# A change to a kernel

A Trainium2 kernel in raw Bass. Each change is traced through the code before it is run; then its result is given, and at the end why.

## The inputs

From the reference program:

~~~python
kernel_name = 'mk_xattn_ffn_d1_seqx_r2_4e8f8d'
~~~

The reference program's inputs, by name, type and shape:

~~~text
x: float32 [2, 2048, 512]
ctx_1024: float32 [2, 77, 512]
L0_xattn_Wq: float32 [512, 512]
L0_xattn_bq: float32 [512]
L0_xattn_Wk: float32 [512, 512]
L0_xattn_bk: float32 [512]
L0_xattn_Wv: float32 [512, 512]
L0_xattn_bv: float32 [512]
L0_xattn_Wo: float32 [512, 512]
L0_xattn_bo: float32 [512]
L0_ffn_clip_x: float32 [1]
L0_ffn_clip_down: float32 [1]
L0_ffn_w_gate: float32 [1408, 512]
L0_ffn_w_up: float32 [1408, 512]
L0_ffn_w_down: float32 [512, 1408]
~~~

## The kernel

This version passes the check below. Parts that the changes do not touch are left out, as marked.

~~~python
from contextlib import ExitStack
import concourse.bass as bass
from concourse import mybir
F32, F32R, BF16 = mybir.dt.float32, mybir.dt.float32r, mybir.dt.bfloat16
ALU, ACT, AX = mybir.AluOpType, mybir.ActivationFunctionType, mybir.AxisListType
P = 128
B, N, C = 2, 2048, 512
KEYS = 77
HEADS, HD = 16, 32
I = 1408
TILE = 512
TILES = B * N // TILE
SUBS = TILE // P
KT = C // P
GH = P // HD
GK = GH * KEYS
IT = I // P
SCALE = float(HD) ** -0.5
EPS = 1e-5
ROUND = 1.5 * 2.0 ** 23
QMAX = 127.0
REDUCE_MAX = bass.bass_isa.ReduceOp.max
SLOTS = 6
PIECES = [(0, 3), (3, 6), (6, 9), (9, IT)]
SECOND_HALF = [("Q", 0), ("T", 0), ("Q", 1), ("A", 0), ("T", 1), ("Q", 2), ("A", 1), ("T", 2), ("Q", 3), ("A", 2),
# ... lines 26 to 31 stand in the diff
    scores=2 * SUBS, row_max=2 * SUBS, neg_max=2 * SUBS, exps=2 * SUBS, row_sum=SUBS, inv_sum=2 * SUBS, probs=2 * SUBS,
    pT=2 * KT, pT_copy0=KT, pT_copy1=KT, attn=2 * KT, o_lead=KT, o_trail=KT, res_bias=1,
    o_proj=SUBS, x1=SUBS, ln2_stats=SUBS, ln2_mean=SUBS, ln2_keep=1, ln2_var=1, ln2_rstd=1, neg_mean=1,
    abs_dev=SUBS, ln2_max=SUBS, rstd_keep=1, dev_scaled=1,
    max_run=1, norm2=SUBS, magic2=1, int2=1, clip2=1, xq_T=2, xq_copy=2,
    gate_up=IT, silu=IT, h=IT, h_max=IT, h_run=1,
    magic3=len(PIECES), int3=len(PIECES), clip3=len(PIECES), down=SUBS, scaled=SUBS, summed=SUBS,
)
def build(nc, x, ctxT, WqT, WkT, WvT, WoT, bq, bk, bv, bo, clip_x, clip_down, w_gate, w_up, w_down, out):
    x1_dram = nc.dram_tensor("x1_dram", (TILES, P, SUBS, C), F32, kind="Internal").ap()
    h_dram = nc.dram_tensor("h_dram", (TILES - SLOTS, P, IT, TILE), F32, kind="Internal").ap()
# ... lines 43 to 46 left out
    with top:
        sems = {}
        def sem(name):
            if name not in sems:
                sems[name] = top.enter_context(nc.semaphore(name))
            return sems[name]
        def after(eng, step, t, k=None):
            if isinstance(t, int) and t < 0:
                return
            n = COUNT[step]
            eng.wait_ge(sem(step), n * t + (n if k is None else k + 1))
        def done(ins, step):
            ins.then_inc(sem(step), 1)
        def landed(eng, name, n):
            if isinstance(n, int) and n <= 0:
                return
            eng.wait_ge(sem(name), 16 * n)
        def sb(stack, name, shape, dt):
            return stack.enter_context(nc.sbuf_tensor(name, shape, dt))
# ... lines 66 to 68 left out
        ident_b = sb(top, "ident_b", [P, P], BF16)
        sgu = sb(top, "sgu", [P, 2 * IT], F32)
        sgu_x = sb(top, "sgu_x", [P, 2 * IT], F32)
        swd = sb(top, "swd", [P, KT], F32)
        mv2 = sb(top, "mv2", [P, TILES, SUBS, 2], F32)
        rstd2 = sb(top, "rstd2", [P, TILES, SUBS], F32)
        amax = sb(top, "amax", [P, 2, SUBS], F32)
# ... lines 76 to 78 left out
        ps = top.enter_context(nc.psum_tensor("ps", [P, 8, 512], F32))
# ... lines 80 to 82 left out
        res = sb(s1, "res", [P, 2, SUBS, C], F32)
        xT = sb(s1, "xT", [P, 2, KT, TILE], F32R)
        qT = sb(s1, "qT", [P, 2, KT, TILE], F32R)
        oT = sb(s1, "oT", [P, 2, KT, TILE], F32R)
# ... lines 87 to 91 left out
        pT = sb(s1, "pT", [KEYS, GH, TILE], F32)
        bo_b = sb(s1, "bo_b", [P, C], F32)
        dev = sb(s1, "dev", [P, 2, C], F32)
        neg_mean = sb(s1, "neg_mean", [P, SUBS], F32)
        stats = sb(s1, "stats", [P, SUBS, 6], F32)
        stats2 = sb(s1, "stats2", [P, SUBS, 6], F32)
# ... lines 98 to 100 left out
        mvt = sb(s1, "mvt", [P, SUBS, 2], F32)
        var2 = sb(s1, "var2", [P, SUBS], F32)
# ... lines 103 to 117 left out
        top.enter_context(s2)
        x1in = sb(s2, "x1in", [P, 2, SUBS, C], F32)
        hs = sb(s2, "hs", [P, SLOTS, IT, TILE], F32)
        xqT = sb(s2, "xqT", [P, 2, KT, TILE], BF16)
        xq = sb(s2, "xq", [P, SUBS, C], BF16)
        sg = sb(s2, "sg", [P, 2, TILE], F32)
        hst = sb(s2, "hst", [P, 2, TILE], F32)
# ... lines 125 to 131 stand in the diff
        wk_raw, wv_raw = xin[:, 0, :, :], xin[:, 1, :, :]
        NGU, NW = 2 * IT, 2 * IT + KT
        BATCHES = [(s * IT + a, min(4, IT - a)) for s in range(2) for a in range(0, IT, 4)]
        D_STAGE = [pr[:, :, :].rearrange("p s n -> p (s n)")[:, r * I:(r + 1) * I] for r in range(KT - 1)]
        D_STAGE.append(res[:, 1, :, :].rearrange("p s c -> p (s c)")[:, KT * B * KEYS:KT * B * KEYS + I])
        block = top.enter_context(nc.Block())
        def pairs(eng, body):
            body(0, True, False)
            with eng.Fori(1, TILES // 2 - 1) as i:
                body(i, False, False)
            body(TILES // 2 - 1, False, True)
        def pick(ap, i):
            if isinstance(i, int):
                return ap[i]
            return ap[bass.ds(i, 1)].squeeze(0)
        def number(eng, t):
# ... lines 148 to 153 stand in the diff
        GU_AGO = [next(d for d in range(1, 2 * IT) if GU_BANK[n - d] == GU_BANK[n]) for n in range(2 * IT)]
        def stage(j):
            if j >= NGU:
                return D_STAGE[j - NGU]
            n = max(m for m, (a, _) in enumerate(BATCHES) if a <= j)
            return gu_stage[:, n, j - BATCHES[n][0], :]
        def w_bank(j):
            if j < NGU:
                return ps[:, 4 + j % 4, :]
            first = 2 + 3 * (j % 2)
            return ps[:, first:first + 3, :].rearrange("p b n -> p (b n)")[:, 0:I]
# ... lines 165 to 176 left out
        def _(sp):
# ... lines 178 to 181 left out
            def load_gu(n):
                a, m = BATCHES[n]
                w, row = (w_gate, a * P) if a < IT else (w_up, (a - IT) * P)
                sp.dma_start(gu_stage[:, n, 0:m, :], w[row:row + m * P, :].rearrange("(u p) c -> p u c", p=P))\
# ... lines 186 to 206 left out
            def store_x1(t, par):
                row = number(sp, t)
                after(sp, "x1", t)
                sp.dma_start(pick(x1_dram, row), res[:, par, :, :]).then_inc(sem(f"st_x1{par}"), 16)
            def body(i, first, last):
                for par in range(2):
                    t = i * 2 + par
                    ahead = number(sp, i + 1)
                    stored = number(sp, i * 16)
                    after(sp, "abs_dev", t - 2)
                    if not first:
                        sp.sem_inc(sem("sp_carry"), 1)
                        sp.wait_ge(sem(f"st_x1{par}"), stored)
                    sp.dma_start(res[:, par, :, :], pick(x_v[:, par], i)).then_inc(sem(f"ld_r{par}"), 16)
# ... lines 221 to 226 stand in the diff
            store_x1(TILES - 1, 1)
# ... lines 228 to 235 stand in the diff
                for par in range(2):
                    ahead = number(sp, i * 2 + 2 + par)
                    after(sp, "int2", i * 2 + par)
                    sp.dma_start(x1in[:, par, :, :], pick(x1_dram, ahead)).then_inc(sem(f"ld_y{par}"), 16)
            for t in range(SLOTS, TILES):
                for it in range(IT):
                    after(sp, "h", t, it)
                    n = (t - SLOTS) * IT + it
                    sp.dma_start(h_dram[t - SLOTS, :, it, :], hst[:, n % 2, :]).then_inc(sem(f"st_h{n % 2}"), 16)
            for par in range(2):
                after(sp, "int2", TILES - 2 + par)
                sp.dma_start(x1in[:, par, :, :], x1_dram[par]).then_inc(sem(f"ld_z{par}"), 16)
            spilled = (TILES - SLOTS) * IT
            landed(sp, "st_h0", (spilled + 1) // 2)
            landed(sp, "st_h1", spilled // 2)
            def out_body(i, first, last):
                for par in range(2):
# ... lines 253 to 255 left out
                    if first:
# ... lines 257 to 259 left out
                    sp.dma_start(pick(out_v[:, par], i), x1in[:, par, :, :]).then_inc(sem(f"st_o{par}"), 16)
                    if not last:
                        sp.wait_ge(sem(f"st_o{par}"), stored)
                        sp.dma_start(x1in[:, par, :, :], pick(x1_dram, ahead)).then_inc(sem(f"ld_z{par}"), 16)
            pairs(sp, out_body)
            for par in range(2):
                landed(sp, f"st_o{par}", TILES // 2)
        @block.gpsimd
        def _(pool):
            for m in (ident, ident_b):
# ... lines 270 to 272 left out
            for m in (ident, ident_b):
# ... lines 274 to 278 left out
            pool.dma_start(col(CX), clip_x.partition_broadcast(P)).then_inc(sem("ld_cx"), 16)
            pool.dma_start(col(CD), clip_down.partition_broadcast(P)).then_inc(sem("ld_cd"), 16)
# ... lines 281 to 283 left out
            def w_round(j):
                pool.wait_ge(sem("w_inv"), W_READY[j])
                w = stage(j)
                pool.tensor_scalar(w, w, winv[:, j:j + 1], ROUND, ALU.mult, ALU.add).then_inc(sem("w_int_pool"), 1)
# ... lines 288 to 291 left out
            def ln2_(t):
                after(pool, "ln2_var", t)
                after(pool, "dev_scaled", t - 1)
                done(pool.tensor_tensor(rs2[:, :], var2[:, :], half[:, :], ALU.pow), "ln2_rstd")
            def tile(t, par, nth, first, last):
                landed(pool, f"ld_r{par}", nth)
                done(pool.tensor_tensor(res[:, par, :, :], res[:, par, :, :],
                                        bo_b[:, :].unsqueeze(1).to_broadcast([P, SUBS, C]), ALU.add), "res_bias")
                for k in range(SUBS):
                    for hf in range(2):
# ... lines 302 to 304 left out
                        done(pool.tensor_tensor(rows, rows,
                                                inv[:, k, heads].unsqueeze(2).to_broadcast([P, 2 * GH, KEYS]),
                                                ALU.mult), "probs")
                if not last:
                    ln1(t + 2)
                if not (first and par == 0):
# ... lines 311 to 317 left out
            def body(i, first, last):
                for par in range(2):
                    tile(i * 2 + par, par, i + 1, first, last)
            pairs(pool, body)
            ln2_(TILES - 1)
            pool.wait_ge(sem("amax"), 1)
            pool.partition_all_reduce(col(MXA), col(MX), P, REDUCE_MAX).then_inc(sem("amax_all"), 1)
            pool.wait_ge(sem("hmax"), 1)
            pool.partition_all_reduce(col(MHA), col(MH), P, REDUCE_MAX).then_inc(sem("hmax_all"), 1)
            def out_body(i, first, last):
                for par in range(2):
                    t = i * 2 + par
                    landed(pool, f"ld_z{par}", i + 1)
                    for k in range(SUBS):
                        after(pool, "scaled", t, k)
                        row = x1in[:, par, k, :]
                        done(pool.tensor_tensor(row, row, sg[:, k % 2, :], ALU.add), "summed")
            pairs(pool, out_body)
        @block.scalar
        def _(act):
            def w_round(j):
                act.wait_ge(sem("w_inv"), W_READY[j])
                w = stage(j)
                act.activation(w, w, ACT.Identity, bias=col(MAGIC), scale=winv[:, j:j + 1])\
                   .then_inc(sem("w_int_act"), 1)
            def w_copy(j):
                act.wait_ge(sem("w_T"), j + 1)
                dst, src = w_layout(j)
                act.activation(dst, src, ACT.Identity, bias=col(NMAGIC)).then_inc(sem("w_copy_act"), 1)
# ... lines 347 to 355 left out
            for g in range(KT):
                act.wait_ge(sem("k_proj"), g + 1)
                for b in range(B):
                    for j in range(GH):
                        rows = slice(HD * j, HD * (j + 1))
                        act.activation(kbd[rows, b, 0, g, j * KEYS:(j + 1) * KEYS],
                                       ps[rows, g, b * KEYS:(b + 1) * KEYS], ACT.Identity,
                                       bias=bqk[rows, 1, g:g + 1]).then_inc(sem("k_lead"), 1)
# ... lines 364 to 373 left out
            def x_lead(t, k):
                after(act, "xT", t, k)
                after(act, "q_proj", t - 1)
                done(act.activation(xT[:, 0, k, :], x_bank(t, k), ACT.Copy), "x_lead")
            def q_lead(t, g):
                after(act, "q_proj", t, g)
                after(act, "scores", t - 1)
                done(act.activation(qT[:, 0, g, :], ps[:, g % 2, :], ACT.Identity, bias=bqk[:, 0, g:g + 1]), "q_lead")
            def exps(t, k, hf):
# ... lines 383 to 385 left out
                for h in range(2 * GH * hf, 2 * GH * (hf + 1)):
                    src = ps[:, 2 + h // GH, (h % GH) * KEYS:(h % GH + 1) * KEYS]
                    sums = dict(accum_out=sm[:, k, h:h + 1]) if hf == 0 else {}
                    m = act.activation(pr[:, k, h * KEYS:(h + 1) * KEYS], src, ACT.Exp, bias=nmx[:, k, h:h + 1],
                                       scale=SCALE, **sums)
                done(m, "exps")
            def pT_copy0(t, g):
# ... lines 393 to 397 left out
                done(act.activation(pT[:, 0:2, :], ps[0:KEYS, 2:4, :], ACT.Copy), "pT_copy0")
            def abs_dev(t, par, k):
                after(act, "neg_mean", t)
                if k >= 2:
                    after(act, "ln2_max", t, k - 2)
                else:
                    after(act, "ln2_max", t - 1, k + 2)
                done(act.activation(dev[:, k % 2, :], res[:, par, k, :], ACT.Abs, bias=neg_mean[:, k:k + 1]),
                     "abs_dev")
            def o_lead(t, g):
                after(act, "attn", t, 2 * g + 1)
                if g == 0:
                    after(act, "o_proj", t - 1)
                done(act.activation(oT[:, 0, g, :], ps[:, 6 + g % 2, :], ACT.Copy), "o_lead")
            def tile(t, par, first, last):
# ... lines 413 to 416 left out
                    if not last and k < SUBS - 1:
                        x_lead(t + 1, k)
                    exps(t, k, 1)
                for s in TAKEN:
                    if s[0] == "Q" and not last:
                        q_lead(t + 1, s[1])
                    if s[0] == "T":
# ... lines 424 to 431 stand in the diff
                x_lead(0, k)
            w_round(NGU + 2)
            for g in range(KT):
                q_lead(0, g)
                if g == 1:
                    w_copy(NGU)
            w_copy(NGU + 2)
            act.wait_ge(sem("ld_cx"), 16)
            act.activation(col(EX), col(CX), ACT.Exp, scale=-1.0).then_inc(sem("e_clip"), 1)
            act.wait_ge(sem("ld_cd"), 16)
            act.activation(col(ED), col(CD), ACT.Exp, scale=-1.0).then_inc(sem("e_clip"), 1)
            def body(i, first, last):
# ... lines 444 to 453 stand in the diff
            def xq_copy(t, par, b):
                after(act, "xq_T", t, b)
                after(act, "gate_up", t - 2)
                src = ps[:, 6 + b, :].bitcast(BF16).rearrange("p (k n) -> p k n", k=2)
                done(act.activation(xqT[:, par, 2 * b:2 * b + 2, :], src, ACT.Copy), "xq_copy")
            magic2(0, 0)
            xq_copy(0, 0, 0)
            xq_copy(0, 0, 1)
            def gate_body(i, first, last):
                for par in range(2):
                    t = i * 2 + par
                    for it in range(IT):
# ... lines 466 to 471 left out
                        done(act.activation(sg[:, n % 2, :], ps[:, 2 * GU_BANK[n], :], ACT.Silu,
                                            scale=sgu_x[:, it:it + 1]), "silu")
                        if not (last and par) and it == 2:
                            magic2(t + 1, 1 - par)
                        if not (last and par) and it == 8:
                            xq_copy(t + 1, 1 - par, 0)
                            xq_copy(t + 1, 1 - par, 1)
            pairs(act, gate_body)
            act.wait_ge(sem("scale_h"), 1)
            def out_body(i, first, last):
                for par in range(2):
                    t = i * 2 + par
                    for m, (a, b) in enumerate(PIECES):
                        if last and m == 0:
                            landed(act, f"ld_h{par}", 1)
                        blk = (hs[:, par, a:b, :] if last else pick_slot(t)[:, a:b, :])
                        done(act.activation(blk, blk, ACT.Identity, bias=col(MAGIC), scale=col(INVH)), "magic3")
            pairs(act, out_body)
        @block.vector
        def _(dve):
            links = [0]
            def link(ins):
                links[0] += 1
                ins.then_inc(sem("dve_link"), 1)
                dve.wait_ge(sem("dve_link"), links[0])
            def carry():
                dve.memset(col(SPARE), 0.0)
            dve.memset(col(MAGIC), ROUND).then_inc(sem("magic"), 1)
            dve.memset(col(NMAGIC), -ROUND).then_inc(sem("magic"), 1)
            link(dve.memset(amax[:, 1, :], 0.0))
            link(dve.memset(hmax[:, 1, :], 0.0))
            def w_max(a, m, rows):
                link(dve.tensor_reduce(wamax[:, a:a + m], rows, AX.X, ALU.max, apply_absolute_value=True))
                link(dve.reciprocal(winv[:, a:a + m], wamax[:, a:a + m]))
                dve.tensor_scalar(winv[:, a:a + m], winv[:, a:a + m], QMAX, None, ALU.mult).then_inc(sem("w_inv"), 1)
# ... lines 507 to 512 left out
            def w_copy(j):
                dve.wait_ge(sem("w_T"), j + 1)
                dst, src = w_layout(j)
                dve.tensor_scalar(dst, src, ROUND, None, ALU.subtract).then_inc(sem("w_copy_dve"), 1)
            def w_trail(m):
                raw, w = ((wk_raw, wq), (wv_raw, wo))[m]
                dve.wait_ge(sem("w_lead"), m + 1)
                dve.tensor_tensor(w[:, 1, :, :], raw, w[:, 0, :, :].bitcast(F32), ALU.subtract)\
# ... lines 521 to 524 left out
            for b in range(B):
                dve.wait_ge(sem("v_proj"), b + 1)
                dve.tensor_tensor(v_sb[:, b, :], ps[0:KEYS, 4 + b, :], pT[:, 0, :], ALU.add).then_inc(sem("v_bias"), 1)
            w_max_gu(2)
            for g in range(KT):
                dve.wait_ge(sem("k_lead"), (g + 1) * B * GH)
                for b in range(B):
                    for j in range(GH):
                        rows = slice(HD * j, HD * (j + 1))
                        dve.scalar_tensor_tensor(
                            kbd[rows, b, 1, g, j * KEYS:(j + 1) * KEYS], ps[rows, g, b * KEYS:(b + 1) * KEYS],
                            bqk[rows, 1, g:g + 1], kbd[rows, b, 0, g, j * KEYS:(j + 1) * KEYS].bitcast(F32),
                            ALU.add, ALU.subtract).then_inc(sem("k_trail"), 1)
# ... lines 538 to 548 left out
            def ln1_stats(t, par, nth, k):
                if k == 0:
                    landed(dve, f"ld_x{par}", nth)
                    after(dve, "ln1_mean", t - 1)
                done(dve.bn_stats(stats[:, k, :], xin[:, par, k, :]), "ln1_stats")
            def ln1_mean(t):
# ... lines 555 to 557 left out
                for k in range(SUBS):
                    done(dve.bn_aggr(mv1[:, k, :], stats[:, k, :]), "ln1_mean")
                after(dve, "ln1_mean", t)
                after(dve, "ln1_rstd", t - 1)
                done(dve.tensor_scalar(var1[:, :], mv1[:, :, 1], EPS, None, ALU.add), "ln1_var")
            def ln1(t, par, nth):
                for k in range(SUBS):
                    ln1_stats(t, par, nth, k)
                ln1_mean(t)
            def ln1_out(t, par):
                after(dve, "ln1_rstd", t)
                for k in range(SUBS):
                    row = xin[:, par, k, :]
                    done(dve.tensor_scalar(row, row, mv1[:, k, 0:1], rstd1[:, k:k + 1], ALU.subtract, ALU.mult),
                         "ln1_out")
            def x_trail(t, k):
                after(dve, "x_lead", t, k)
                done(dve.tensor_tensor(xT[:, 1, k, :], x_bank(t, k), xT[:, 0, k, :].bitcast(F32), ALU.subtract),
                     "x_trail")
            def q_trail(t, g):
                after(dve, "q_lead", t, g)
                done(dve.scalar_tensor_tensor(qT[:, 1, g, :], ps[:, g % 2, :], bqk[:, 0, g:g + 1],
                                              qT[:, 0, g, :].bitcast(F32), ALU.add, ALU.subtract), "q_trail")
            def row_max(t, k, hf):
                after(dve, "scores", t, 2 * k + hf)
                heads = slice(2 * GH * hf, 2 * GH * (hf + 1))
                src = ps[:, 2 + 2 * hf:4 + 2 * hf, 0:GK].rearrange("p g (h n) -> p g h n", n=KEYS)
                if k == 0 and hf == 0:
                    after(dve, "neg_max", t - 1)
                done(dve.tensor_reduce(mx[:, k, heads], src, AX.X, ALU.max), "row_max")
# ... lines 588 to 590 left out
                done(dve.tensor_scalar(nmx[:, k, heads], mx[:, k, heads], -SCALE, None, ALU.mult), "neg_max")
            def inv_sum(t, k, hf):
                after(dve, "exps", t, 2 * k + hf)
                heads = slice(2 * GH * hf, 2 * GH * (hf + 1))
                if hf:
                    done(dve.tensor_reduce(sm[:, k, heads], pr[:, k, :].rearrange("p (h n) -> p h n", n=KEYS)[:, heads],
                                           AX.X, ALU.add), "row_sum")
# ... lines 598 to 600 left out
                done(dve.reciprocal(inv[:, k, heads], sm[:, k, heads]), "inv_sum")
            def pT_copy1(t, g):
                after(dve, "pT", t, 2 * g + 1)
                if g:
                    after(dve, "attn", t, 2 * (g - 1) + 1)
                else:
                    after(dve, "attn", t - 1)
                done(dve.tensor_scalar(pT[:, 2:4, :], ps[0:KEYS, 4:6, :], 1.0, None, ALU.mult), "pT_copy1")
            def o_trail(t, g):
                after(dve, "o_lead", t, g)
                done(dve.tensor_tensor(oT[:, 1, g, :], ps[:, 6 + g % 2, :], oT[:, 0, g, :].bitcast(F32),
                                       ALU.subtract), "o_trail")
# ... lines 613 to 619 stand in the diff
                    done(dve.bn_stats(stats2[:, k, :], res[:, par, k, :]), "ln2_stats")
                after(dve, "ln2_var", t - 1)
                after(dve, "ln2_stats", t)
                carry()
                for k in range(SUBS):
                    done(dve.bn_aggr(mvt[:, k, :], stats2[:, k, :]), "ln2_mean")
                after(dve, "ln2_mean", t)
                after(dve, "abs_dev", t - 1)
                done(dve.tensor_scalar(neg_mean[:, :], mvt[:, :, 0], -1.0, None, ALU.mult), "neg_mean")
                done(dve.tensor_scalar(pick_tile(mv2, t), mvt[:, :, :], 1.0, None, ALU.mult), "ln2_keep")
                after(dve, "ln2_rstd", t - 1)
                done(dve.tensor_scalar(var2[:, :], mvt[:, :, 1], EPS, None, ALU.add), "ln2_var")
            def pick_tile(buf, t):
                return buf[:, t] if isinstance(t, int) else buf[:, bass.ds(t, 1)].squeeze(1)
            def ln2_max(t, k):
                after(dve, "abs_dev", t, k)
                if k == 0:
                    after(dve, "max_run", t - 1)
                done(dve.tensor_reduce(amax[:, 0, k:k + 1], dev[:, k % 2, :], AX.X, ALU.max), "ln2_max")
            def ln2_run(t):
                after(dve, "ln2_rstd", t)
                done(dve.tensor_scalar(pick_tile(rstd2, t), rs2[:, :], 1.0, None, ALU.mult), "rstd_keep")
                after(dve, "ln2_max", t)
# ... lines 643 to 648 stand in the diff
                    if k:
                        inv_sum(t, k - 1, 1)
                    if nth2 is not None:
# ... lines 652 to 658 stand in the diff
                        x_trail(t + 1, k)
                    inv_sum(t, k, 0)
                inv_sum(t, SUBS - 1, 1)
                if nth2 is not None:
                    ln1_mean(t + 2)
                for s in TAKEN:
                    if s[0] == "Q" and not last:
                        q_trail(t + 1, s[1])
                    if s[0] == "T":
# ... lines 668 to 681 stand in the diff
            w_copy(15)
            ln1(0, 0, 1)
            w_copy(17)
            ln1_out(0, 0)
            for j in range(19, NGU, 2):
                w_copy(j)
            w_max_d(1)
# ... lines 689 to 692 left out
            dve.tensor_scalar(sgu[:, :], wamax[:, 0:NGU], 1.0 / QMAX, None, ALU.mult).then_inc(sem("w_scale"), 1)
            dve.tensor_scalar(swd[:, :], wamax[:, NGU:NW], 1.0 / QMAX, None, ALU.mult).then_inc(sem("w_scale"), 1)
            for g in range(KT):
                q_trail(0, g)
                if g == 0:
                    ln1(1, 1, 1)
                if g == 2:
                    w_copy(NGU + 1)
            ln1_out(1, 1)
            w_copy(NGU + 3)
            def body(i, first, last):
# ... lines 704 to 740 stand in the diff
                    dst = None
                    for it in range(IT):
                        n = par * IT + it
                        before = dst
                        after(dve, "silu", t, it)
                        if it:
                            after(dve, "h", t, it - 1)
                        else:
                            after(dve, "h_run", t - 1)
                        if last:
                            m = (t - SLOTS) * IT + it
                            landed(dve, f"st_h{m % 2}", m // 2)
                            dst = hst[:, m % 2, :]
                            if m >= 2:
                                after(dve, "h_max", SLOTS, m - 2)
                        else:
                            dst = pick_slot(t)[:, it, :]
                        done(dve.scalar_tensor_tensor(dst, ps[:, 2 * GU_BANK[n] + 1, :], sgu_x[:, IT + it:IT + it + 1],
                                                      sg[:, n % 2, :], ALU.mult, ALU.mult), "h")
                        if it:
                            done(dve.tensor_reduce(hmax[:, 0, it - 1:it], before, AX.X, ALU.max,
                                                   apply_absolute_value=True), "h_max")
                        if not (last and par) and it == 1:
                            norm2(t + 1, 1 - par, i + 1 + par)
# ... lines 765 to 768 left out
                    done(dve.tensor_reduce(hmax[:, 0, IT - 1:IT], dst, AX.X, ALU.max,
                                           apply_absolute_value=True), "h_max")
# ... lines 771 to 773 left out
            after(dve, "h_run", TILES - 1)
            dve.tensor_reduce(col(MH), hmax[:, 1, :], AX.X, ALU.max).then_inc(sem("hmax"), 1)
            dve.wait_ge(sem("hmax_all"), 1)
            dve.wait_ge(sem("ld_sw"), 16)
            link(dve.tensor_scalar(col(SH), col(MHA), col(ED), 1.0 / QMAX, ALU.mult, ALU.mult))
            dve.reciprocal(col(INVH), col(SH)).then_inc(sem("scale_h"), 1)
            link(dve.tensor_scalar(sw_b[:, :].rearrange("q (k p) -> q k p", k=KT),
                                   sw_pk[:, :].rearrange("q (p k) -> q k p", k=KT), col(SH), None, ALU.mult))
            def round3(t, par, m, last):
# ... lines 783 to 788 left out
                done(dve.tensor_scalar(blk, src, ROUND, QMAX, ALU.subtract, ALU.min), "int3")
                after(dve, "int3", t, m)
                done(dve.tensor_scalar(blk, blk, -QMAX - 1.0, None, ALU.max), "clip3")
            def scaled(t, par, k):
# ... lines 793 to 797 left out
                done(dve.tensor_tensor(sg[:, k % 2, :], ps[:, 4 * par + k, :], sw_b[:, :], ALU.mult), "scaled")
            def out_body(i, first, last):
                for par in range(2):
                    t = i * 2 + par
                    for m in range(SUBS):
                        round3(t, par, m, last)
                        if not (first and par == 0):
                            scaled(t - 1, 1 - par, m)
            pairs(dve, out_body)
            for k in range(SUBS):
                scaled(TILES - 1, 1, k)
        @block.tensor
        def _(pe):
# ... lines 811 to 813 left out
            for g in range(KT):
                for k in range(KT):
                    m = pe.matmul(ps[:, g, 0:B * KEYS], wk_raw[:, k, g * P:(g + 1) * P], ctx_t[:, k, :],
# ... lines 817 to 819 left out
            for b in range(B):
                for k in range(KT):
                    m = pe.matmul(ps[0:KEYS, 4 + b, :], ctx_t[:, k, b * KEYS:(b + 1) * KEYS], wv_raw[:, k, :],
# ... lines 823 to 826 left out
            def w_T(j):
# ... lines 828 to 830 left out
                elif j < NGU + 2:
# ... lines 832 to 836 left out
                w, dst = stage(j), w_bank(j)
                for k in range(w.shape[1] // P):
                    m = pe.transpose(dst[:, k * P:(k + 1) * P], w[:, k * P:(k + 1) * P], ident[:, :])
# ... lines 840 to 842 left out
            def products(dst, n, stationary, moving):
                for s, (a, b) in enumerate(((0, 0), (1, 0), (0, 1))):
                    for k in range(n):
                        m = pe.matmul(dst, stationary(a, k), moving(b, k), start=(s == 0 and k == 0),
                                      stop=(s == 2 and k == n - 1))
                return m
            def x_T(t, par, k):
                after(pe, "ln1_out", t)
                alone = isinstance(t, int) and t == 0
                if k > alone:
                    after(pe, "x_trail", t, k - 1 - alone)
                elif not alone:
# ... lines 855 to 857 left out
                done(m, "xT")
            def q_proj(t, g):
                if g == 0:
                    after(pe, "x_trail", t)
                elif g == 1:
                    after(pe, "x1", t - 2)
                else:
                    after(pe, "q_trail", t, g - 2)
                done(products(ps[:, g % 2, :], KT,
                              lambda a, k: wq[:, a, k, g * P:(g + 1) * P], lambda b, k: xT[:, b, k, :]), "q_proj")
            def scores(t, par, k, hf):
                for g in (2 * hf, 2 * hf + 1):
# ... lines 870 to 875 left out
                    m = products(ps[:, 2 + g, 0:GK], 1,
                                 lambda a, _: qT[:, a, g, k * P:(k + 1) * P], lambda b, _: kbd[:, par, b, g, :])
                done(m, "scores")
            def p_T(t, g):
                after(pe, "probs", t, 2 * (SUBS - 1) + g // 2)
                for hf in range(2):
# ... lines 882 to 885 left out
                    for j in (2 * hf, 2 * hf + 1):
                        h = g * GH + j
                        for k in range(SUBS):
                            m = pe.transpose(ps[0:KEYS, 2 + j, k * P:(k + 1) * P], pr[:, k, h * KEYS:(h + 1) * KEYS],
                                             ident[:, :])
                    done(m, "pT")
            def attn(t, par, g):
# ... lines 893 to 895 left out
                    after(pe, "o_trail", t, g - 2)
                else:
                    after(pe, "o_trail", t - 1, g + 2)
                for j in range(GH):
                    h = g * GH + j
                    m = pe.matmul(ps[HD * j:HD * (j + 1), 6 + g % 2, :], v_sb[:, par, h * HD:(h + 1) * HD],
                                  pT[:, j, :], start=True, stop=True)
# ... lines 903 to 927 stand in the diff
                        p_T(t, s[1])
                    if s[0] == "A":
                        attn(t, par, s[1])
            pe.wait_ge(sem("k_trail"), KT * B * GH)
            for k in range(KT):
                x_T(0, 0, k)
            pe.wait_ge(sem("w_split"), 2)
# ... lines 935 to 938 left out
            w_T(NW - 1)
            w_copied(pe, NW - 1)
            w_copied(pe, NW - 2)
            def body(i, first, last):
                for par in range(2):
                    tile(i * 2 + par, par, first, last and par == 1)
            pairs(pe, body)
# ... lines 946 to 960 stand in the diff
            after(pe, "x1", TILES - 1)
            def gate_body(i, first, last):
                for par in range(2):
                    t = i * 2 + par
                    after(pe, "xq_copy", t)
                    for it in range(IT):
                        n = par * IT + it
# ... lines 968 to 972 left out
                        for part in range(2):
                            for k in range(KT):
                                m = pe.matmul(ps[:, 2 * GU_BANK[n] + part, :],
# ... lines 976 to 978 left out
                        if not (last and par) and it == 7:
                            xq_T(t + 1)
            pairs(pe, gate_body)
            after(pe, "h", TILES - 1)
            def out_body(i, first, last):
                for par in range(2):
                    t = i * 2 + par
                    for m, (a, b) in enumerate(PIECES):
                        after(pe, "clip3", t, m)
                        for k in range(SUBS):
                            if m == 0:
                                after(pe, "scaled", t - 2, k)
                            for j in range(a, b):
                                mm = pe.matmul(ps[:, 4 * par + k, :], hq[:, par, j, k * P:(k + 1) * P],
# ... lines 993 to 997 left out
def kernel(**inputs):
# ... lines 999 to 1003 left out
    arrays = {
        "x": a("x"),
        "ctxT": a("ctx_1024").reshape(B * KEYS, C).T,
        "WqT": a("L0_xattn_Wq").T, "WkT": a("L0_xattn_Wk").T,
        "WvT": a("L0_xattn_Wv").T, "WoT": a("L0_xattn_Wo").T,
        "bq": a("L0_xattn_bq").reshape(KT, P).T, "bk": a("L0_xattn_bk").reshape(KT, P).T,
# ... lines 1010 to 1020 left out
~~~

## The check

Each version is built for the chip and then run in the instruction-level simulator with its race detector on. The run must end, and the outputs must be finite and agree with the reference within bounds. A version can fail by a data race, a semaphore race, a deadlock, NaN or inf, wrong values, a read of memory that it has not written, or a refusal by the build. The simulator fills memory that was never written with NaN and refuses most reads of bytes that still belong to an earlier tile. The race detector takes semaphore waits and drains, with what follows from them, as order. Queue order serves between TensorE's matmuls and transposes, except in the row-tile case below; on another engine it does not order a compute instruction's write after an earlier compute instruction's read, whatever the distance. It also counts as data races, when nothing orders them, two engines on one PSUM bank and 32-partition quadrant, reads included; two matmuls from different row tiles of one tiling mode into one bank and quadrant; and two Pool instructions in which different Q7 cores both read or both write the same 16 partitions, the cores being counted from each operand's start partition. A wait on an engine's compute instruction covers its earlier compute instructions. Most reads of SBUF or PSUM bytes last written under another tensor's name are refused, padding included.

## Change 1, to the kernel above

~~~diff
--- before.py
+++ after.py
@@ -26,6 +26,9 @@
                ("T", 3), ("A", 3)]
 TAKEN = [("Q", 0), ("T", 0), ("Q", 1), ("T", 1), ("A", 0), ("Q", 2), ("T", 2), ("A", 1), ("Q", 3), ("A", 2),
          ("T", 3), ("A", 3)]
+LN2_AT = {("T", 0): "M", ("A", 0): "01", ("A", 1): "23", ("A", 2): "R"}
+LN2_AT_LAST = {("A", 3): "M0123R"}
+LAST_FILL = {("Q", 1): 2, ("Q", 2): 3}
 COUNT = dict(
     ln1_stats=SUBS, ln1_mean=SUBS, ln1_var=1, ln1_rstd=1, ln1_out=SUBS,
     xT=KT, x_lead=KT, x_trail=KT, q_proj=KT, q_lead=KT, q_trail=KT,
@@ -125,7 +128,7 @@
         sw_pk = sb(s2, "sw_pk", [P, C], F32)
         sw_b = sb(s2, "sw_b", [P, C], F32)
         hq = wguT[:, :, :].rearrange("p k n -> p (k n)").rearrange("p (a i n) -> p a i n", a=2, i=IT)
-        MAGIC, CX, CD, EX, ED, SX, INVX, SH, INVH, MX, MXA, MH, MHA, SPARE, NMAGIC = range(15)
+        MAGIC, CX, CD, EX, ED, SX, INVX, SH, INVH, MX, MXA, MH, MHA, SPARE, NMAGIC, SPARE_ACT = range(16)
         def col(c):
             return cst[:, c:c + 1]
         ctx_sb = res[:, 1, :, :].rearrange("p s c -> p (s c)")[:, 0:KT * B * KEYS].rearrange("p (k n) -> p k n", k=KT)
@@ -148,6 +151,8 @@
             return t if isinstance(t, int) else eng.snap(t)
         def x_bank(t, k):
             return ps[:, k % 2 if isinstance(t, int) and t == 0 else 0, :]
+        def o_bank(t, k):
+            return ps[:, k % 2 if isinstance(t, int) and t == TILES - 1 else 1, :]
         def pick_slot(t):
             return hs[:, t, :, :] if isinstance(t, int) else hs[:, bass.ds(t, 1), :, :].squeeze(1)
         GU_BANK = [1 if n == 2 * IT - 1 else n % 3 for n in range(2 * IT)]
@@ -221,6 +226,11 @@
                     if not last:
                         after(sp, "xT", t)
                         sp.dma_start(xin[:, par, :, :], pick(x_v[:, par], ahead)).then_inc(sem(f"ld_x{par}"), 16)
+                    if last and par:
+                        after(sp, "xT", TILES - 1)
+                        for q in range(2):
+                            landed(sp, f"st_x1{q}", 1)
+                            sp.dma_start(x1in[:, q, :, :], x1_dram[q]).then_inc(sem(f"ld_y{q}"), 16)
                     if not (first and par == 0):
                         store_x1(t - 1, 1 - par)
             pairs(sp, body)
@@ -228,8 +238,6 @@
             for par in range(2):
                 landed(sp, f"st_x1{par}", TILES // 2)
             sp.wait_ge(sem("scale_x"), 2)
-            for par in range(2):
-                sp.dma_start(x1in[:, par, :, :], x1_dram[par]).then_inc(sem(f"ld_y{par}"), 16)
             sp.dma_start(sw_pk[:, :], swd_dram.rearrange("p k -> (p k)").partition_broadcast(P))\
               .then_inc(sem("ld_sw"), 16)
             with sp.Fori(0, TILES // 2 - 1) as i:
@@ -424,8 +432,9 @@
                         pT_copy0(t, s[1])
                     if s[0] == "A":
                         o_lead(t, s[1])
-                    if s in (("A", 0), ("A", 1)) and not first:
-                        for k in ((0, 1) if s[1] == 0 else (2, 3)):
+                    ln2_step = (LN2_AT_LAST if last else LN2_AT).get(s, "") if not first else ""
+                    for k in range(SUBS):
+                        if str(k) in ln2_step:
                             abs_dev(t - 1, 1 - par, k)
             w_round(NGU)
             for k in range(KT):
@@ -444,10 +453,16 @@
                 tile(i * 2, 0, first, False)
                 tile(i * 2 + 1, 1, False, last)
             pairs(act, body)
-            for k in range(SUBS):
-                abs_dev(TILES - 1, 1, k)
+            act.activation(col(SPARE_ACT), col(MAGIC), ACT.Silu)
             act.wait_ge(sem("scale_x"), 2)
             def magic2(t, par):
+                if isinstance(t, int) and t == 0:
+                    for k in range(SUBS):
+                        after(act, "norm2", t, k)
+                        row = x1in[:, par, k, :]
+                        done(act.activation(row, row, ACT.Identity, bias=col(MAGIC), scale=col(INVX)),
+                             "magic2" if k == SUBS - 1 else "first_magic2")
+                    return
                 after(act, "norm2", t)
                 rows = x1in[:, par, :, :]
                 done(act.activation(rows, rows, ACT.Identity, bias=col(MAGIC), scale=col(INVX)), "magic2")
@@ -613,7 +628,7 @@
             def x1(t, par, k):
                 after(dve, "o_proj", t, k)
                 after(dve, "res_bias", t)
-                done(dve.tensor_tensor(res[:, par, k, :], ps[:, 1, :], res[:, par, k, :], ALU.add), "x1")
+                done(dve.tensor_tensor(res[:, par, k, :], o_bank(t, k), res[:, par, k, :], ALU.add), "x1")
             def ln2_stats(t, par):
                 after(dve, "x1", t)
                 for k in range(SUBS):
@@ -643,6 +658,12 @@
                 done(dve.tensor_tensor(amax[:, 0, :], amax[:, 0, :], rs2[:, :], ALU.mult), "dev_scaled")
                 after(dve, "dev_scaled", t)
                 done(dve.tensor_tensor(amax[:, 1, :], amax[:, 1, :], amax[:, 0, :], ALU.max), "max_run")
+            def norm2(t, par, nth):
+                landed(dve, f"ld_y{par}", nth)
+                for k in range(SUBS):
+                    row = x1in[:, par, k, :]
+                    done(dve.tensor_scalar(row, row, pick_tile(mv2, t)[:, k, 0:1], pick_tile(rstd2, t)[:, k:k + 1],
+                                           ALU.subtract, ALU.mult), "norm2")
             def tile(t, par, nth2, first, last):
                 for k in range(SUBS):
                     row_max(t, k, 0)
@@ -652,7 +673,7 @@
                         ln1_stats(t + 2, par, nth2, k)
                     if not last and k == SUBS - 1:
                         x_trail(t + 1, k)
-                    if not (first and par == 0):
+                    if not (first and par == 0) and not (last and k in LAST_FILL.values()):
                         x1(t - 1, 1 - par, k)
                     row_max(t, k, 1)
                     if not last and k < SUBS - 1:
@@ -668,14 +689,18 @@
                         pT_copy1(t, s[1])
                     if s[0] == "A":
                         o_trail(t, s[1])
-                    if not (first and par == 0):
-                        if s == ("T", 0):
-                            ln2_stats(t - 1, 1 - par)
-                        if s in (("A", 0), ("A", 1)):
-                            for k in ((0, 1) if s[1] == 0 else (2, 3)):
-                                ln2_max(t - 1, k)
-                        if s == ("A", 2):
-                            ln2_run(t - 1)
+                    if last and s in LAST_FILL:
+                        x1(t - 1, 1 - par, LAST_FILL[s])
+                    ln2_step = (LN2_AT_LAST if last else LN2_AT).get(s, "") if not (first and par == 0) else ""
+                    if "M" in ln2_step:
+                        ln2_stats(t - 1, 1 - par)
+                    for k in range(SUBS):
+                        if str(k) in ln2_step:
+                            ln2_max(t - 1, k)
+                    if "R" in ln2_step:
+                        ln2_run(t - 1)
+                    if last and s == ("A", 0):
+                        norm2(0, 0, 1)
                     if s == ("T", 3) and nth2 is not None:
                         ln1_out(t + 2, par)
             w_copy(13)
@@ -704,37 +729,60 @@
                 for par in range(2):
                     tile(i * 2 + par, par, None if last else i + 2, first, last and par == 1)
             pairs(dve, body)
-            for k in range(SUBS):
-                x1(TILES - 1, 1, k)
-            ln2_stats(TILES - 1, 1)
-            for k in range(SUBS):
-                ln2_max(TILES - 1, k)
-            ln2_run(TILES - 1)
-            after(dve, "max_run", TILES - 1)
-            dve.tensor_reduce(col(MX), amax[:, 1, :], AX.X, ALU.max).then_inc(sem("amax"), 1)
             dve.wait_ge(sem("e_clip"), 2)
             for e in (EX, ED):
                 link(dve.tensor_scalar(col(e), col(e), 1.0, None, ALU.add))
                 link(dve.reciprocal(col(e), col(e)))
+            t = TILES - 1
+            after(dve, "max_run", t - 1)
+            after(dve, "dev_scaled", t - 1)
+            for k in range(SUBS):
+                x1(t, 1, k)
+                after(dve, "x1", t, k)
+                done(dve.bn_stats(stats2[:, k, :], res[:, 1, k, :]), "ln2_stats")
+                after(dve, "ln2_stats", t, k)
+                done(dve.bn_aggr(mvt[:, k, :], stats2[:, k, :]), "ln2_mean")
+                after(dve, "ln2_mean", t, k)
+                if k == SUBS - 1:
+                    done(dve.tensor_scalar(var2[:, :], mvt[:, :, 1], EPS, None, ALU.add), "ln2_var")
+                if k >= 2:
+                    after(dve, "ln2_max", t, k - 2)
+                dve.tensor_scalar(dev[:, k % 2, :], res[:, 1, k, :], mvt[:, k, 0:1], None, ALU.subtract)\
+                   .then_inc(sem("last_dev"), 1)
+                dve.wait_ge(sem("last_dev"), k + 1)
+                done(dve.tensor_reduce(amax[:, 0, k:k + 1], dev[:, k % 2, :], AX.X, ALU.max,
+                                       apply_absolute_value=True), "ln2_max")
+            ln2_run(t)
+            after(dve, "max_run", t)
+            dve.tensor_reduce(col(MX), amax[:, 1, :], AX.X, ALU.max).then_inc(sem("amax"), 1)
+            done(dve.tensor_scalar(mv2[:, t], mvt[:, :, :], 1.0, None, ALU.mult), "ln2_keep")
             dve.wait_ge(sem("amax_all"), 1)
             link(dve.tensor_scalar(col(SX), col(MXA), col(EX), 1.0 / QMAX, ALU.mult, ALU.mult))
+            dve.reciprocal(col(INVX), col(SX)).then_inc(sem("scale_x"), 1)
             dve.tensor_scalar(sgu_x[:, :], sgu[:, :], col(SX), None, ALU.mult).then_inc(sem("scale_x"), 1)
-            dve.reciprocal(col(INVX), col(SX)).then_inc(sem("scale_x"), 1)
-            def norm2(t, par, nth):
-                landed(dve, f"ld_y{par}", nth)
-                for k in range(SUBS):
-                    row = x1in[:, par, k, :]
-                    done(dve.tensor_scalar(row, row, pick_tile(mv2, t)[:, k, 0:1], pick_tile(rstd2, t)[:, k:k + 1],
-                                           ALU.subtract, ALU.mult), "norm2")
             def round2(t, par):
+                if isinstance(t, int) and t == 0:
+                    for k in range(SUBS):
+                        last_k = k == SUBS - 1
+                        dve.wait_ge(sem("magic2" if last_k else "first_magic2"), 1 if last_k else k + 1)
+                        ins = dve.tensor_scalar(xq[:, k, :], x1in[:, par, k, :], ROUND, QMAX, ALU.subtract, ALU.min)
+                        if last_k:
+                            done(ins, "int2")
+                            after(dve, "int2", 0)
+                        else:
+                            link(ins)
+                        done(dve.tensor_scalar(xq[:, k, :], xq[:, k, :], -QMAX - 1.0, None, ALU.max),
+                             "clip2" if last_k else "first_clip2")
+                    return
                 after(dve, "magic2", t)
                 after(dve, "xq_T", t - 1)
                 done(dve.tensor_scalar(xq[:, :, :], x1in[:, par, :, :], ROUND, QMAX, ALU.subtract, ALU.min), "int2")
                 after(dve, "int2", t)
                 done(dve.tensor_scalar(xq[:, :, :], xq[:, :, :], -QMAX - 1.0, None, ALU.max), "clip2")
             dve.wait_ge(sem("scale_x"), 2)
-            norm2(0, 0, 1)
             round2(0, 0)
+            for par in range(2):
+                landed(dve, f"st_x1{par}", TILES // 2)
             def gate_body(i, first, last):
                 for par in range(2):
                     t = i * 2 + par
@@ -903,25 +951,30 @@
                     if j % 2:
                         done(m, "attn")
             def o_proj(t, k):
-                if k:
-                    after(pe, "x1", t, k - 1)
-                else:
+                alone = isinstance(t, int) and t == TILES - 1
+                if k > alone:
+                    after(pe, "x1", t, k - 1 - alone)
+                elif k == 0:
                     after(pe, "o_trail", t)
-                    if not (isinstance(t, int) and t == TILES - 1):
+                    if alone:
+                        after(pe, "x1", t - 1)
+                    else:
                         after(pe, "q_trail", t + 1)
-                done(products(ps[:, 1, :], KT,
+                done(products(o_bank(t, k), KT,
                               lambda a, g: oT[:, a, g, k * P:(k + 1) * P], lambda b, g: wo[:, b, g, :]), "o_proj")
             def tile(t, par, first, last):
                 for k in range(SUBS):
                     scores(t, par, k, 0)
                     if not last and k == SUBS - 1:
                         x_T(t + 1, 1 - par, k)
-                    if not (first and par == 0):
+                    if not (first and par == 0) and not (last and k in LAST_FILL.values()):
                         o_proj(t - 1, k)
                     if not last and k < SUBS - 1:
                         x_T(t + 1, 1 - par, k)
                     scores(t, par, k, 1)
                 for s in SECOND_HALF:
+                    if last and s in LAST_FILL:
+                        o_proj(t - 1, LAST_FILL[s])
                     if s[0] == "Q" and not last:
                         q_proj(t + 1, s[1])
                     if s[0] == "T":
@@ -946,15 +999,24 @@
             for k in range(SUBS):
                 o_proj(TILES - 1, k)
             def xq_T(t):
-                after(pe, "clip2", t)
+                def one(k, s):
+                    dst = ps[:, 6 + k // 2, :].bitcast(BF16)[:, (k % 2) * TILE + s * P:(k % 2) * TILE + (s + 1) * P]
+                    return pe.transpose(dst, xq[:, s, k * P:(k + 1) * P], ident_b[:, :])
                 if isinstance(t, int) and t == 0:
                     after(pe, "o_trail", TILES - 1)
-                else:
-                    after(pe, "xq_copy", t - 1)
+                    for s in range(SUBS):
+                        last_s = s == SUBS - 1
+                        pe.wait_ge(sem("clip2" if last_s else "first_clip2"), 1 if last_s else s + 1)
+                        for k in range(KT):
+                            m = one(k, s)
+                            if last_s and k % 2:
+                                done(m, "xq_T")
+                    return
+                after(pe, "clip2", t)
+                after(pe, "xq_copy", t - 1)
                 for k in range(KT):
                     for s in range(SUBS):
-                        dst = ps[:, 6 + k // 2, :].bitcast(BF16)[:, (k % 2) * TILE + s * P:(k % 2) * TILE + (s + 1) * P]
-                        m = pe.transpose(dst, xq[:, s, k * P:(k + 1) * P], ident_b[:, :])
+                        m = one(k, s)
                     if k % 2:
                         done(m, "xq_T")
             xq_T(0)
~~~

### Trace

1. The diff, in order.
   - New tables `LN2_AT`, `LN2_AT_LAST`, `LAST_FILL`; new column `SPARE_ACT` = 15.
   - `o_bank`: PSUM bank 1, or banks 0/1 for tile 7.
   - SP: the first `x1in` loads move into the last pass (`ld_y0`, `ld_y1`), and the old ones go.
   - ACT: `abs_dev` placement, no `abs_dev` for tile 7, a dummy Silu, and `magic2` of tile 0 by rows (`first_magic2`).
   - DVE: `x1` reads `o_bank`; `norm2` moves up; the last tile is reordered; the tail is rewritten with `last_dev`; `round2` of tile 0 goes by rows (`first_clip2`); new `st_x1` waits.
   - PE: `o_proj` waits, `LAST_FILL`, `xq_T` of tile 0 by rows.

2. TILES = 8, and `pairs` unrolls i = 0 and 3. PE and DVE pass `last and par == 1`, and ACT passes `last` only for the odd tile, so only t = 7 is last. For tiles 1 to 6 `LN2_AT` gives M at T0, 01 at A0, 23 at A1 and R at A2, the old places. ACT guards with `not first`, which is true for tile 1, matching DVE.

3. Can t = 7 deadlock? PE runs T0, then `o_proj(6,2)` needing x1(6,1), A0, T1, then `o_proj(6,3)` needing x1(6,2). DVE does x1(6,0) and x1(6,1) in its first loop, then copies T0, then x1(6,2) at Q1, T1, o_trail(7,0), x1(6,3). ACT's `o_lead(7,0)` waits for all of `o_proj(6)`. Its last member needs x1(6,2), which DVE issues before it waits on that lead. PE's T1 lies before the fill and needs only T0's copies, while A1 comes after. No cycle closes.

4. Is oT overwritten under `o_proj(6)`? `after(act, "o_proj", t - 1)` at g == 0 waits for count 28, fills included. `o_trail` follows `o_lead`. Closed.

5. At A3, ACT issues abs_dev(6,0..3) after its lead, and DVE issues the stats, then ln2_max 0..3, then the run. abs_dev(6,2) needs ln2_max(6,0), which needs abs_dev(6,0) and DVE's own max_run(5). The Pool call of `ln2_` in the tile lies in left-out lines. `ln2_` itself needs ln2_var(6) and dev_scaled(5), and both come. No printed line puts a later need before it.

6. PSUM in the tail: `alone` is 1 for tile 7. k = 0 goes to bank 0 and waits o_trail(7) and x1(6) (count 28). k = 1 goes to bank 1, whose reader x1(6,3) is covered by that wait. k = 2 waits x1(7,0), and k = 3 waits x1(7,1). Bank 0's earlier users, x_T(7) and q_proj(7,2), were read up to q_trail(7), awaited at o_proj(6,0). DVE reads the same `o_bank`. The two engines stay in separate banks.

7. Early load: SP at t = 7 waits `st_x11` >= 48, and at t = 6 waited `st_x10` >= 48, so the stores of tiles 0 to 5 have landed. The added waits for 16 are already satisfied, and no in-flight increment can meet them ambiguously. The data in `x1_dram[0]` and `x1_dram[1]` is there.

8. Which s1 bytes does `x1in` cover? It is first in s2, 2·4·512·4 = 16384 bytes. The printed s1 list starts at `res` after three left-out lines, and `xin`, with the same indexing, is not printed elsewhere. The wait on xT(7) is exactly xin's last reader, and covers ln1_out(7) through PE. If the first tensor were `res`, the load would clobber it; the layout is left out and the printed wait fits xin. `xin` has no later load, since `ld_x` is under `not last`.

9. `norm2(0,0,1)` after A0 waits ld_y0 >= 16. SP issues that load after xT(7), made by PE in tile 6, so no cycle. mv2[:,0] and rstd2[:,0] were written in tile 1 and later DVE waits cover them. The four increments match COUNT.

10. DVE tail: max_run(6) covers the earlier reads of stats2, mvt, amax and dev. Pool's read of var2 ended with ln2_rstd(6), awaited in `ln2_run(6)`. For k = 0: x1, wait, bn_stats, wait 29, bn_aggr, wait 29, dev, `last_dev` 1, reduce. For k = 2, dev slot 0 waits ln2_max(7,0). For k = 3, var2 is written after all four means. Absolute deviation moves into the reduce, with the same value. ln2_keep(7) is covered by the linked SX instruction before any norm2(7).

11. Missing counts: abs_dev(7) and neg_mean(7) are never incremented. SP waits abs_dev up to tile 5, neg_mean(6) waits abs_dev(5), and nothing printed waits for tile 7's. No hang.

12. Scaling: INVX and sgu_x both increment `scale_x`, and waiters take 2. ACT's row k waits norm2 k+1. DVE waits first_magic2 1, 2, 3, then magic2 1. Each int write is linked or awaited before its clip. int2 comes once, on row 3, so SP's refill of x1in[0] covers every row.

13. PE waits first_clip2 1, 2, 3, then clip2 1. xq_T is incremented on row 3 at k = 1 and k = 3. The first completes bank 6 and the second bank 7, in issue order, as the Trainium skill's PSUM page states for matmuls. ACT copies bank 6 while PE may write bank 7: different banks. The transposes clear only bits, so other rows' data survives. o_trail(7) closes the old reads of banks 6 and 7.

14. Store of res[:,1] for tile 7: the old path ordered s2 writes behind it through ld_y. Now DVE waits `st_x1` 64 on both semaphores before `gate_body` writes `hs`. Before that wait only x1in, xq and xqT are written. xqT starts at 16384 + 135168 = 151552 bytes into s2, far past `res`. Closed.

15. `SPARE_ACT` needs a 16th column in `cst`, whose declaration is left out. The Silu's operands are otherwise legal and its output is never read.

16. The riskiest new access is the early DMA into `x1in` over live s1 space, closed by `after(sp, "xT", TILES - 1)` given xin's place. The residual doubts are that layout and cst's width. Every printed order closes, so the forecast is a pass.

Verdict before the run: it passes the check (chance of passing: 83 in 100).

### Result

The version passed the check.

## Why change 1 passed

A near version deadlocked:

~~~text
DeadlockException: Deadlock detected!
simulate(): machine quiescent with 10 timeline(s) still parked — deadlock:
  Core 0: DVE waits for an instruction of its own.
  The program has branches, so an instruction said to be still to come may never run.
  Core 0: DVE is stuck at I-3362 (TensorScalarPtr, kernel.py:774): int2 (Sem136) is 1 and must be >= 2. DVE I-3418 (TensorScalarPtr, kernel.py:772) would add 1, but comes 41 instructions after this wait, on the same engine; 3 more instructions would add to it.
[cut]
~~~

From that version to this one (the hunks that bear on the fault; 6 others are left out):

~~~diff
--- before.py
+++ after.py
@@ -764,5 +766,10 @@
                         last_k = k == SUBS - 1
                         dve.wait_ge(sem("magic2" if last_k else "first_magic2"), 1 if last_k else k + 1)
-                        link(dve.tensor_scalar(xq[:, k, :], x1in[:, par, k, :], ROUND, QMAX, ALU.subtract, ALU.min))
+                        ins = dve.tensor_scalar(xq[:, k, :], x1in[:, par, k, :], ROUND, QMAX, ALU.subtract, ALU.min)
+                        if last_k:
+                            done(ins, "int2")
+                            after(dve, "int2", 0)
+                        else:
+                            link(ins)
                         done(dve.tensor_scalar(xq[:, k, :], xq[:, k, :], -QMAX - 1.0, None, ALU.max),
                              "clip2" if last_k else "first_clip2")
~~~

The easiest place to break is the new row-wise branch of `round2` for tile 0. The old single instruction counted on `int2`. The new branch counts rows 0 to 2 through `link` or private semaphores, yet later code still assumes one `int2` per tile.

The rule comes from the code: with `int2=1` in COUNT, `after(eng, "int2", t)` waits for t + 1. Tile 0 must therefore add one. The line that keeps this right is `done(ins, "int2")` under `if last_k:`. The next line waits for 1, so row 3 is written before its clip, and `link(ins)` orders the other rows.

The near version passed every row to `link(...)`, so tile 0 added nothing. Its message fits exactly: `int2 (Sem136) is 1 and must be >= 2`. The 1 is tile 1's own increment, and tile 1's `after(dve, "int2", t)` needs 2. The next increment is named as coming 41 instructions later on the same queue, so DVE waits on itself.

The six other hunks between the two versions are not printed, so what they change cannot be read here; the message names only `int2`. The pass covers the orders of the whole version in the simulator. Row 3's increment also lets SP refill `x1in` only after all four rows are read, since a wait on a DVE instruction covers its earlier ones (the checker's stated rule).

On a chip. No chip run of this version is shown, and a pass in the simulator leaves that open.

The trace in hindsight. The forecast was right. Step 12 decided it: `int2 comes once, on row 3`, the very count the near version lacked, though the step followed it only to SP's refill and not to tile 1's wait for 2. Step 14 is false in "only x1in, xq and xqT are written": ACT's Silu into `sg` is not held by DVE's `st_x1` wait in any printed line. `sg` begins at 16384 + 135168 + 8192 + 4096 = 163840 bytes in s2, beyond `xqT`. Steps 5, 8 and 15 rested on left-out lines: Pool's `ln2_` call, the place of `xin`, and the width of `cst`; step 14's "far past `res`" also rests on the left-out layout. The pass settles these for the checker.

To carry over. When one tile's instruction is split into rows with private semaphores, check that the shared per-tile semaphore still gets its full COUNT for that tile, by working out the value that the next tile's wait needs.
